# A change to a kernel

A Trainium2 kernel in Tile for eight cores. Each change is traced through the code before it is run; then its result is given, and at the end why.

## The inputs

From the reference program:

~~~python
kernel_name = 'mk_cond_resid_d4_seqx_r8_66fecd'
~~~

The reference program's inputs, by name, type and shape, before any split over the cores:

~~~text
x: bfloat16 [64, 32, 256]
cond_2048: bfloat16 [64, 256]
L0_cond_ada_w: bfloat16 [256, 1536]
L0_cond_ada_b: bfloat16 [1536]
L0_cond_qkv_w: bfloat16 [256, 6144]
L0_cond_qkv_b: bfloat16 [6144]
L0_cond_out_w: bfloat16 [2048, 256]
L0_cond_out_b: bfloat16 [256]
L0_cond_ffn_w1: bfloat16 [256, 1024]
L0_cond_ffn_b1: bfloat16 [1024]
L0_cond_ffn_w2: bfloat16 [1024, 256]
L0_cond_ffn_b2: bfloat16 [256]
L1_cond_W_ih: bfloat16 [256, 768]
L1_cond_W_hh: bfloat16 [256, 768]
L1_cond_b_ih: bfloat16 [768]
L1_cond_b_hh: bfloat16 [768]
L2_cond_rms_weight: bfloat16 [256]
L2_cond_Wk: bfloat16 [256, 256]
L2_cond_Wo: bfloat16 [256, 256]
L2_cond_ln_gamma: bfloat16 [256]
L2_cond_ln_beta: bfloat16 [256]
L3_cond_coupling: bfloat16 [256, 256]
L3_cond_bias: bfloat16 [256]
~~~

## The kernel

This version passes the check below.

~~~python
import math
import concourse.bass as bass
import concourse.tile as tile
from concourse import mybir
from concourse.masks import make_identity
F32 = mybir.dt.float32
BF16 = mybir.dt.bfloat16
ACT = mybir.ActivationFunctionType
ALU = mybir.AluOpType
AX = mybir.AxisListType
PE, DVE, ACTE, POOL = (mybir.EngineType.PE, mybir.EngineType.DVE, mybir.EngineType.Activation, mybir.EngineType.Pool)
DT = 0.01
A1 = 0.5 * DT
EPS_FHN = 0.08
ALPHA = 0.7
BETA = 0.8
CLAMP = 20.0
SHIFT = ALPHA / BETA
KAPPA = 0.5 * DT * EPS_FHN
A_ADA, A_QKV, A_OWN, A_END = 0, 12, 60, 76
R_OUT, R_F2, R_RMS, R_GAM, R_BET, R_L3B, R_C1, R_END = 0, 2, 4, 6, 8, 10, 12, 14
def input_shard_spec():
    return {"x": (("core_a", "core_b", "hbm"), None, None)}
def kernel(tc, ins, outs):
    nc = tc.nc
    out = outs[0]
    pid = nc.scalar.partition_id()
    with tc.sbuf_pool(name="const", bufs=1) as cp, tc.sbuf_pool(name="work", bufs=2) as wp:
        ident = cp.tile([128, 128], BF16, name="ident")
        make_identity(nc, ident[:])
        rowsA = cp.tile([A_END, 128], BF16, name="rowsA")
        rowsB = cp.tile([R_END, 128], BF16, name="rowsB")
        x_tok = cp.tile([128, 2, 256], BF16, name="x_tok")
        nc.sync.dma_start(out=x_tok[:], in_=ins["x"][:, :, :].rearrange("(g b) t d -> (b t) g d", g=2))
        nc.scalar.dma_start(out=rowsA[A_OWN:A_OWN + 16, :], in_=ins["cond_2048"][bass.ds(pid * 8, 8), :].rearrange("b (c p) -> (b c) p", p=128))
        nc.sync.dma_start(out=rowsA[A_ADA:A_ADA + 12, :], in_=ins["L0_cond_ada_b"][:].rearrange("(r p) -> r p", p=128))
        nc.sync.dma_start(out=rowsA[A_QKV:A_QKV + 48, :], in_=ins["L0_cond_qkv_b"][:].rearrange("(r p) -> r p", p=128))
        asrc = ins["L0_cond_ada_w"][:, :].rearrange("(k p) m -> p k m", p=128)
        ada_w1 = cp.tile([128, 2, 512], BF16, name="ada_w1")
        nc.sync.dma_start(out=ada_w1[:], in_=asrc[:, :, 0:512])
        qkv_w = [cp.tile([128, 2, 3, 512], BF16, name=f"qkv_w{i}") for i in range(4)]
        qsrc = ins["L0_cond_qkv_w"][:, :].rearrange("(k p) (w m) -> p k w m", p=128, w=3)
        for i in range(4):
            for w in (1, 0, 2):
                nc.sync.dma_start(out=qkv_w[i][:, :, w, :], in_=qsrc[:, :, w, i * 512:(i + 1) * 512])
        ada_w2 = cp.tile([128, 2, 1024], BF16, name="ada_w2")
        nc.sync.dma_start(out=ada_w2[:], in_=asrc[:, :, 512:1536])
        for row, key in ((R_OUT, "L0_cond_out_b"), (R_F2, "L0_cond_ffn_b2"), (R_RMS, "L2_cond_rms_weight"),
                         (R_GAM, "L2_cond_ln_gamma"), (R_BET, "L2_cond_ln_beta"), (R_L3B, "L3_cond_bias")):
            nc.sync.dma_start(out=rowsB[row:row + 2, :], in_=ins[key][:].rearrange("(r p) -> r p", p=128))
        nc.sync.dma_start(out=rowsB[R_C1:R_C1 + 2, :], in_=ins["cond_2048"][1, :].rearrange("(r p) -> r p", p=128))
        b1row = cp.tile([1, 1024], BF16, name="b1row")
        nc.sync.dma_start(out=b1row[:], in_=ins["L0_cond_ffn_b1"][:].unsqueeze(0))
        brz = cp.tile([2, 512], BF16, name="brz")
        bn = cp.tile([1, 2, 256], BF16, name="bn")
        for i, key in enumerate(("L1_cond_b_ih", "L1_cond_b_hh")):
            nc.sync.dma_start(out=brz[i:i + 1, :], in_=ins[key][0:512].unsqueeze(0))
            nc.sync.dma_start(out=bn[0:1, i, :], in_=ins[key][512:768].unsqueeze(0))
        wnat = cp.tile([128, 3, 2, 256], BF16, name="wnat")
        for j, key in enumerate(("L2_cond_Wk", "L2_cond_Wo", "L3_cond_coupling")):
            nc.sync.dma_start(out=wnat[:, j], in_=ins[key][:, :].rearrange("(k p) m -> p k m", p=128))
        out_w = cp.tile([128, 16, 256], BF16, name="out_w")
        nc.sync.dma_start(out=out_w[:], in_=ins["L0_cond_out_w"][:, :].rearrange("(h p) m -> p h m", p=128))
        w1 = cp.tile([128, 2, 1024], BF16, name="w1")
        nc.sync.dma_start(out=w1[:], in_=ins["L0_cond_ffn_w1"][:, :].rearrange("(k p) m -> p k m", p=128))
        w2 = cp.tile([128, 8, 256], BF16, name="w2")
        nc.sync.dma_start(out=w2[:], in_=ins["L0_cond_ffn_w2"][:, :].rearrange("(k p) m -> p k m", p=128))
        wih = cp.tile([128, 2, 768], BF16, name="wih")
        nc.sync.dma_start(out=wih[:], in_=ins["L1_cond_W_ih"][:, :].rearrange("(k p) m -> p k m", p=128))
        whh = cp.tile([128, 2, 768], BF16, name="whh")
        nc.sync.dma_start(out=whh[:], in_=ins["L1_cond_W_hh"][:, :].rearrange("(k p) m -> p k m", p=128))
        ones = cp.tile([128, 128], BF16, name="ones")
        nc.vector.memset(ones[:], 1.0)
        eps6 = cp.tile([128, 1], F32, name="eps6")
        nc.vector.memset(eps6[:], 1e-6)
        junk = cp.tile([128, 4], F32, name="junk")
        VA = cp.tile([128, A_END], F32, name="VA")
        V = cp.tile([128, R_END], F32, name="V")
        ada1 = cp.tile([128, 4, 8], F32, name="ada1")
        ada2 = cp.tile([128, 8, 8], F32, name="ada2")
        x1s = cp.tile([128, 2, 8, 32], F32, name="x1s")
        x1b = cp.tile([128, 2, 256], BF16, name="x1b")
        x2s = cp.tile([128, 2, 8, 32], F32, name="x2s")
        cown = VA[:, A_OWN:A_OWN + 16].rearrange("p (b c) -> p c b", c=2)
        def mm(o, l, r, start, stop):
            nc.tensor.matmul(o, l, r, start=start, stop=stop, skip_group_check=True)
        with tc.psum_pool(name="ps0", bufs=4) as pp, tc.psum_pool(name="ps0b", bufs=1) as pb, tc.sbuf_pool(name="l1", bufs=1) as gp, \
                tc.sbuf_pool(name="lw", bufs=3) as lw, tc.sbuf_pool(name="l0", bufs=1) as lp:
            def bank(dt=F32, n=512):
                return pp.tile([128, n], dt, name="bank", tag="bank")
            warm = bank()
            for i in range(18):
                mm(warm[:, :256], ones[:], ones[:].unsqueeze(1).broadcast_to([128, 2, 128]), True, True)
            xn = lp.tile([128, 2, 256], BF16, name="xn")
            mv = lp.tile([128, 2, 2], F32, name="mv")
            for g in range(2):
                st = wp.tile([128, 6], F32, name="st")
                nc.vector.bn_stats(st[:], x_tok[:, g, :])
                nc.vector.bn_aggr(mv[:, g, :], st[:])
            sd = lp.tile([128, 2], F32, name="sd")
            rstd = lp.tile([128, 2], F32, name="rstd")
            nc.scalar.activation(sd[:], mv[:, :, 1], ACT.Sqrt, bias=eps6[:], scale=1.0)
            nc.scalar.activation(junk[:, 0:2], sd[:], ACT.Exp, scale=-1.0)
            nc.vector.reciprocal(rstd[:], sd[:])
            for g in range(2):
                nc.vector.tensor_scalar(xn[:, g, :], x_tok[:, g, :], mv[:, g, 0:1], rstd[:, g:g + 1], ALU.subtract, ALU.mult)
            pv = bank(BF16, 1024)
            nc.tensor.transpose(pv[:, :A_END], rowsA[:], ident[:A_END, :A_END])
            condT = lp.tile([128, 2, 8], BF16, name="condT")
            nc.vector.tensor_copy(condT[:].rearrange("p c b -> p b c"), pv[:, A_OWN:A_OWN + 16].rearrange("p (b c) -> p b c", c=2))
            nc.vector.tensor_copy(VA[:], pv[:, :A_END])
            bvb = lp.tile([128, 16], BF16, name="bvb")
            nc.vector.tensor_copy(bvb[:], pv[:, A_QKV + 32:A_QKV + 48])
            def ada_mm(w, n):
                pa = bank()
                pav = pa[:, :n * 8].rearrange("p (m b) -> p m b", b=8)
                for m in range(n):
                    for k in range(2):
                        mm(pav[:, m, :], w[:, k, m * 128:(m + 1) * 128], condT[:, k, :], k == 0, k == 1)
                return pav
            def bc8(ap, n):
                return ap.unsqueeze(2).broadcast_to([128, n, 8])
            pav = ada_mm(ada_w1, 4)
            nc.vector.tensor_tensor(ada1[:, 0:2], pav[:, 0:2], bc8(VA[:, 0:2], 2), ALU.add)
            nc.vector.scalar_tensor_tensor(ada1[:, 2:4], pav[:, 2:4], 1.0, bc8(VA[:, 2:4], 2), ALU.add, ALU.add)
            pxn = [bank(BF16, 1024) for _ in range(2)]
            for c in range(2):
                for g in range(2):
                    nc.tensor.transpose(pxn[c][:, g * 128:(g + 1) * 128], xn[:, g, c * 128:(c + 1) * 128], ident[:])
            x1T = lp.tile([128, 2, 256], BF16, name="x1T")
            b32 = lambda ap: ap.unsqueeze(2).broadcast_to([128, 8, 32])
            t8 = lambda ap: ap.rearrange("p (b t) -> p b t", t=32)
            tmp = [lp.tile([128, 8, 32], F32, name=f"tmp{c}") for c in range(2)]
            for c in range(2):
                nc.vector.tensor_tensor(tmp[c][:], t8(pxn[c][:, 0:256]), b32(ada1[:, 2 + c, :]), ALU.mult)
            nc.gpsimd.tensor_tensor(t8(x1T[:, 0, :]), tmp[0][:], b32(ada1[:, 0, :]), ALU.add)
            nc.vector.tensor_tensor(t8(x1T[:, 1, :]), tmp[1][:], b32(ada1[:, 1, :]), ALU.add)
            for i in range(10):
                mm(warm[:, :256], ones[:], condT[:].rearrange("p c b -> p (c b)").unsqueeze(2).broadcast_to([128, 16, 16]), True, True)
            attnT = lp.tile([128, 16, 256], BF16, name="attnT")
            xT = lp.tile([128, 2, 256], F32, name="xT")
            sc = 128 ** -0.5
            def project(hg):
                W = qkv_w[hg]
                kT = wp.tile([128, 4, 256], BF16, name="kT")
                qT = wp.tile([128, 4, 256], BF16, name="qT")
                vv = wp.tile([128, 2, 512], BF16, name="vv")
                for w, dst in ((1, kT), (0, qT)):
                    for h2 in range(2):
                        pq = bank()
                        for j in range(2):
                            h = h2 * 2 + j
                            for k in range(2):
                                mm(pq[:, j * 256:(j + 1) * 256], W[:, k, w, h * 128:(h + 1) * 128], x1T[:, k, :], k == 0, k == 1)
                        o = dst[:, h2 * 2:h2 * 2 + 2, :]
                        if w == 1:
                            nc.scalar.copy(o.rearrange("p j n -> p (j n)"), pq[:])
                        else:
                            r = A_QKV + hg * 4 + h2 * 2
                            nc.vector.tensor_tensor(o, pq[:].rearrange("p (j n) -> p j n", j=2), VA[:, r:r + 2].unsqueeze(2).broadcast_to([128, 2, 256]), ALU.add)
                return kT, qT, vv
            def project_v(hg, vv):
                for g in range(2):
                    pq = bank()
                    for k in range(2):
                        mm(pq[:], x1T[:, k, g * 128:(g + 1) * 128], qkv_w[hg][:, k, 2, :], k == 0, k == 1)
                    nc.scalar.copy(vv[:, g, :], pq[:])
            def scores(hg, kT, qT):
                ps = bank()
                psv = ps[:, :256].rearrange("p (n t) -> p n t", t=32)
                for g in range(2):
                    for h in range(4):
                        for j in range(4):
                            tk = g * 128 + j * 32
                            mm(psv[32 * j:32 * j + 32, g * 4 + h, :], qT[:, h, tk:tk + 32], kT[:, h, tk:tk + 32], True, True)
                mx = wp.tile([128, 8], F32, name="mx")
                nc.vector.tensor_reduce(mx[:], psv, AX.X, ALU.max)
                sh = wp.tile([128, 8, 32], F32, name="sh")
                nc.vector.tensor_tensor(sh[:], psv, mx[:].unsqueeze(2).broadcast_to([128, 8, 32]), ALU.subtract)
                ex = wp.tile([128, 8, 32], F32, name="ex")
                nc.scalar.activation(ex[:], sh[:], ACT.Exp, scale=sc)
                sm = wp.tile([128, 8], F32, name="sm")
                nc.vector.tensor_reduce(sm[:], ex[:], AX.X, ALU.add)
                rs = wp.tile([128, 8], F32, name="rs")
                nc.vector.reciprocal(rs[:], sm[:])
                pr = wp.tile([128, 8, 32], BF16, name="pr")
                nc.vector.tensor_tensor(pr[:], ex[:], rs[:].unsqueeze(2).broadcast_to([128, 8, 32]), ALU.mult)
                pT = wp.tile([128, 256], BF16, name="pT")
                nc.vector.transpose(pT[:], pr[:].rearrange("p n t -> p (n t)"))
                return pT, ex
            def values(hg, vv, pT):
                po = [pb.tile([128, 512], F32, name=f"po{i}", tag=f"po{i}") for i in range(4)]
                for g in range(2):
                    for h in range(4):
                        for j in range(4):
                            n = g * 4 + h
                            mm(po[j][:, n * 32:n * 32 + 32], vv[32 * j:32 * j + 32, g, h * 128:(h + 1) * 128], pT[32 * j:32 * j + 32, n * 32:n * 32 + 32], True, True)
                for j in range(4):
                    src = po[j][:, :256].rearrange("p (g h t) -> p g h t", g=2, h=4)
                    dst = attnT[:, hg * 4:hg * 4 + 4, :].rearrange("p h (g j t) -> p g j h t", g=2, j=4)[:, :, j]
                    if j % 2 == 0:
                        nc.vector.tensor_copy(dst, src)
                    else:
                        nc.scalar.copy(dst, src)
            def project_out(hg, first, last):
                for g in range(2):
                    for m in range(2):
                        for h in range(4 * hg, 4 * hg + 4):
                            mm(py[:, m * 256 + g * 128:m * 256 + (g + 1) * 128], out_w[:, h, m * 128:(m + 1) * 128], attnT[:, h, g * 128:(g + 1) * 128],
                               first and h == 4 * hg and g == 0 and m == 0, last and h == 15)
            st_ = {}
            for hg in range(4):
                kT, qT, vv = project(hg)
                pT, ex = scores(hg, kT, qT)
                project_v(hg, vv)
                st_[hg] = (vv, pT)
                if hg > 0:
                    values(hg - 1, *st_[hg - 1])
                if hg == 1:
                    px = bank(BF16, 1024)
                    for c in range(2):
                        for g in range(2):
                            o = c * 256 + g * 128
                            nc.tensor.transpose(px[:, o:o + 128], x_tok[:, g, c * 128:(c + 1) * 128], ident[:])
                    nc.scalar.copy(xT[:].rearrange("p c k -> p (c k)"), px[:, :512])
                if hg == 3:
                    py = bank()
                    project_out(0, True, False)
                    project_out(1, False, False)
                    pvb = bank(BF16, 1024)
                    nc.tensor.transpose(pvb[:, :R_END], rowsB[:], ident[:R_END, :R_END])
                    nc.vector.tensor_copy(V[:], pvb[:, :R_END])
                    pav2 = ada_mm(ada_w2, 8)
                    nc.vector.tensor_tensor(ada2[:], pav2, bc8(VA[:, 4:12], 8), ALU.add)
                    nc.vector.tensor_scalar(ada2[:, 4:6], ada2[:, 4:6], 1.0, None, ALU.add)
                    pbv = bank()
                    for m in range(2):
                        for h in range(16):
                            mm(pbv[:, m:m + 1], out_w[:, h, m * 128:(m + 1) * 128], bvb[:, h:h + 1], h == 0, h == 15)
                    ob = lp.tile([128, 2], F32, name="ob")
                    nc.vector.tensor_tensor(ob[:], pbv[:, 0:2], V[:, R_OUT:R_OUT + 2], ALU.add)
                    og = lp.tile([128, 2, 8], F32, name="og")
                    nc.vector.tensor_tensor(og[:], ada2[:, 0:2], bc8(ob[:], 2), ALU.mult)
                    og2 = lp.tile([128, 2, 8], F32, name="og2")
                    nc.vector.tensor_tensor(og2[:], ada2[:, 6:8], bc8(V[:, R_F2:R_F2 + 2], 2), ALU.mult)
                    xg = lp.tile([128, 2, 8, 32], F32, name="xg")
                    xg2 = lp.tile([128, 2, 8, 32], F32, name="xg2")
                    b4 = lambda ap: ap.unsqueeze(3).broadcast_to([128, 2, 8, 32])
                    x4 = xT[:].rearrange("p c (b t) -> p c b t", t=32)
                    nc.gpsimd.tensor_tensor(xg[:], x4, b4(og[:]), ALU.add)
                    nc.gpsimd.tensor_tensor(xg2[:], x4, b4(og2[:]), ALU.add)
                    nc.gpsimd.tensor_tensor(xg2[:], xg2[:], xg[:], ALU.add)
                    project_out(2, False, False)
            values(3, *st_[3])
            nc.scalar.activation(junk[:, 2:4], ex[:, 0, 0:2], ACT.Sqrt)
            project_out(3, False, True)
            moff = lp.tile([128, 128], BF16, name="moff")
            nc.gpsimd.memset(moff[:], -1.0 / 256)
            mdiag = lp.tile([128, 128], BF16, name="mdiag")
            nc.gpsimd.tensor_tensor(mdiag[:], ident[:], moff[:], ALU.add)
            def half(ap, g):
                return ap.rearrange("p c (b t) -> p c b t", t=32)[:, :, 4 * g:4 * g + 4]
            def bh(ap, g):
                return ap[:, :, 4 * g:4 * g + 4].unsqueeze(3).broadcast_to([128, 2, 4, 32])
            def flat(t_):
                return t_[:].rearrange("p c b t -> p c (b t)")
            pr_ = pb.tile([128, 32, 2, 8], F32, name="pr_", tag="po0")
            pz_ = pb.tile([128, 32, 2, 8], F32, name="pz_", tag="po1")
            ph_ = [pb.tile([128, 16, 2, 8, 2], F32, name=f"ph{i}", tag=f"po{2 + i}") for i in range(2)]
            on32 = ones[0:2, 0:1].unsqueeze(2).broadcast_to([2, 8, 32])
            on16 = ones[0:1, 0:1].unsqueeze(2).broadcast_to([1, 8, 16])
            rzv = [(pr_[:, :, c, :].rearrange("p t b -> p b t"), c * 128) for c in range(2)] + \
                  [(pz_[:, :, c, :].rearrange("p t b -> p b t"), 256 + c * 128) for c in range(2)]
            nv = [(th, ph_[th][:, :, c, :, 1].rearrange("p t b -> p b t"), ph_[th][:, :, c, :, 0].rearrange("p t b -> p b t"), c)
                  for th in range(2) for c in range(2)]
            for i, (o, col) in enumerate(rzv):
                mm(o, brz[:, col:col + 128], on32, i % 2 == 0, False)
            for th, oi, oh, c in nv:
                mm(oi, bn[:, 0, c * 128:c * 128 + 128], on16, c == 0, False)
                mm(oh, bn[:, 1, c * 128:c * 128 + 128], on16, False, False)
            wb = pp.tile([128, 512], F32, name="wb", tag="bank")
            def keep_warm(n, src):
                for _ in range(n):
                    mm(wb[:, :256], ones[:], src, True, True)
            keep_warm(6, attnT[:, 15, :])
            hh = [{}, {}]
            for g in range(2):
                d = hh[g]
                t1 = lp.tile([128, 2, 4, 32], F32, name=f"t1_{g}")
                nc.vector.tensor_tensor(t1[:], half(py[:].rearrange("p (c n) -> p c n", c=2), g), bh(ada2[:, 0:2], g), ALU.mult)
                xrb = lp.tile([128, 2, 4, 32], BF16, name=f"xrb{g}")
                nc.vector.tensor_tensor(xrb[:], t1[:], xg[:, :, 4 * g:4 * g + 4], ALU.add)
                xx = lp.tile([128, 2, 4, 32], F32, name=f"xx{g}")
                nc.gpsimd.tensor_tensor(xx[:], t1[:], xg2[:, :, 4 * g:4 * g + 4], ALU.add)
                d.update(t1=t1, xrb=xrb, xx=xx)
            for g in range(2):
                d = hh[g]
                xrb = d["xrb"]
                pc = bank()
                pcv = pc[:, :256].rearrange("p (c n) -> p c n", c=2)
                for m in range(2):
                    mm(pcv[:, m], mdiag[:], flat(xrb)[:, m], m == 0, False)
                    mm(pcv[:, m], moff[:], flat(xrb)[:, 1 - m], False, True)
                keep_warm(3, xrb[:].rearrange("p c b t -> p (c b t)"))
                sq = lp.tile([128, 2, 128], BF16, name=f"sq{g}")
                nc.scalar.activation(sq[:], pcv, ACT.Square)
                d.update(pc=pc, sq=sq)
            for g in range(2):
                d = hh[g]
                pc, sq = d["pc"], d["sq"]
                for m in range(2):
                    mm(pc[:, 256:257], sq[:, m], ones[:, 0:1], False, m == 1)
                keep_warm(3, sq[:].rearrange("p c n -> p (c n)"))
                xs = lp.tile([128, 2, 4, 32], F32, name=f"xs{g}")
                nc.vector.tensor_tensor(xs[:], pc[:, :256].rearrange("p (c b t) -> p c b t", c=2, b=4), bh(ada2[:, 4:6], g), ALU.mult)
                sd2 = lp.tile([128, 1], F32, name=f"sd2{g}")
                nc.scalar.activation(sd2[:], pc[:, 256:257], ACT.Sqrt, bias=eps6[:], scale=1.0 / 256)
                rs2 = lp.tile([128, 1], F32, name=f"rs2{g}")
                nc.vector.reciprocal(rs2[:], sd2[:])
                dg = lp.tile([128, 128], BF16, name=f"dg{g}")
                nc.vector.tensor_scalar(dg[:], ident[:], rs2[:], None, ALU.mult)
                mm(pc[:, 384:512], ones[:], dg[:], False, True)
                keep_warm(4, dg[:].unsqueeze(1).broadcast_to([128, 2, 128]))
                t2 = lp.tile([128, 2, 4, 32], F32, name=f"t2_{g}")
                nc.vector.tensor_tensor(flat(t2), flat(xs), pc[:, 384:512].unsqueeze(1).broadcast_to([128, 2, 128]), ALU.mult)
                x2T = lp.tile([128, 2, 4, 32], BF16, name=f"x2T{g}")
                nc.vector.tensor_tensor(x2T[:], t2[:], bh(ada2[:, 2:4], g), ALU.add)
                d.update(x2T=x2T)
            for g in range(2):
                d = hh[g]
                gl = lp.tile([128, 8, 128], BF16, name=f"gl{g}")
                for m4 in range(2):
                    pf = bank()
                    for j in range(4):
                        m = m4 * 4 + j
                        o = pf[:, j * 128:(j + 1) * 128]
                        mm(o, b1row[:, m * 128:(m + 1) * 128], ones[0:1, :], j == 0, False)
                        for k in range(2):
                            mm(o, w1[:, k, m * 128:(m + 1) * 128], flat(d["x2T"])[:, k], False, k == 1)
                    nc.scalar.activation(gl[:, m4 * 4:m4 * 4 + 4].rearrange("p m n -> p (m n)"), pf[:], ACT.Gelu)
                d["gl"] = gl
            for g in range(2):
                d = hh[g]
                pf2 = bank()
                for m in range(2):
                    for k in range(8):
                        mm(pf2[:, m * 128:(m + 1) * 128], w2[:, k, m * 128:(m + 1) * 128], d["gl"][:, k], k == 0, k == 7)
                t3 = lp.tile([128, 2, 4, 32], F32, name=f"t3_{g}")
                nc.vector.tensor_tensor(t3[:], pf2[:, :256].rearrange("p (c b t) -> p c b t", c=2, b=4), bh(ada2[:, 6:8], g), ALU.mult)
                nc.vector.tensor_tensor(half(x1b[:], g), t3[:], d["xx"][:], ALU.add)
                nc.gpsimd.tensor_tensor(x1s[:, :, 4 * g:4 * g + 4], t3[:], d["xx"][:], ALU.add)
            ps_ = [pp.tile([128, 512], F32, name=f"ps{i}", tag="bank") for i in range(2)]
            lp = gp
            xv = x1b[:].rearrange("p c (b t) -> p c b t", t=32)
            for g in range(2):
                bs = slice(4 * g, 4 * g + 4)
                for o, col in rzv:
                    for k in range(2):
                        mm(o[:, bs], wih[:, k, col:col + 128], xv[:, k, bs], False, False)
                for th, oi, oh, c in nv:
                    for k in range(2):
                        mm(oi[:, bs], wih[:, k, 512 + c * 128:640 + c * 128], xv[:, k, bs, th * 16:th * 16 + 16], False, False)
            def scaled(name, src, v, shape):
                t_ = cp.tile(shape, BF16, name=name)
                nc.gpsimd.tensor_scalar(t_[:], src, v, None, ALU.mult)
                return t_
            def quad(name, c1, c3):
                q = cp.tile([128, 16, 4], F32, name=name)
                nc.vector.memset(q[:], 0.0)
                nc.vector.memset(q[:, :, 1], c1)
                nc.vector.memset(q[:, :, 3], c3)
                return q
            nident = scaled("nident", ident[:], -1.0, [128, 128])
            nident2 = scaled("nident2", ident[:], -2.0, [128, 128])
            n3ident = scaled("n3ident", ident[:], -3.0, [128, 128])
            n15ident = scaled("n15ident", ident[:], -1.5, [128, 128])
            third = 1.0 / 3.0
            qd1 = quad("qd1", A1 / 81.0, -A1 / 3.0)
            qd2 = quad("qd2", 2 * A1 / 81.0, -2 * A1 / 3.0)
            WMAX = A1 * (CLAMP ** 3 / 3.0 - CLAMP)
            KB = KAPPA * BETA
            wkT = cp.tile([128, 2, 256], BF16, name="wkT")
            wom = cp.tile([128, 2, 256], BF16, name="wom")
            wC = cp.tile([128, 2, 256], BF16, name="wC")
            wC2 = cp.tile([128, 2, 256], BF16, name="wC2")
            wC3 = cp.tile([128, 2, 256], BF16, name="wC3")
            wC6 = cp.tile([128, 2, 256], BF16, name="wC6")
            mrow = cp.tile([128, 2, 256], BF16, name="mrow")
            for k in range(2):
                nc.gpsimd.tensor_copy(mrow[:, k, k * 128:(k + 1) * 128], mdiag[:])
                nc.gpsimd.tensor_copy(mrow[:, k, (1 - k) * 128:(2 - k) * 128], moff[:])
            qkbc = cp.tile([128, 2, 128], BF16, name="qkbc")
            x2b = cp.tile([128, 2, 8, 32], BF16, name="x2b")
            blk = cp.tile([128, 2, 8, 8], F32, name="blk")
            blkb = cp.tile([128, 2, 8, 8], BF16, name="blkb")
            xb = cp.tile([128, 2, 8, 32], F32, name="xb")
            xe = cp.tile([128, 2, 8, 32], F32, name="xe")
            x3s = cp.tile([128, 2, 8, 32], F32, name="x3s")
            E = cp.tile([128, 2, 8, 32], F32, name="E")
            AE6 = cp.tile([128, 32, 16], F32, name="AE6")
            AE3b = cp.tile([128, 32, 16], BF16, name="AE3b")
            bsh = gp.tile([128, 2], F32, name="bsh")
            c16 = lambda ap: ap.rearrange("p (c b) -> p c b", c=2)
            rz = gp.tile([128, 32], F32, name="rz")
            nz = gp.tile([128, 32], F32, name="nz")
            nc.vector.memset(rz[:], 0.0)
            nc.vector.memset(nz[:], 0.0)
            hb = lw.tile([128, 32], BF16, name="hb")
            hf = lw.tile([128, 32], F32, name="hf")
            nc.vector.tensor_copy(hb[:, 1::2].rearrange("p (c b) -> p c b", c=2), cown)
            nc.vector.tensor_copy(hf[:, 1::2].rearrange("p (c b) -> p c b", c=2), cown)
            def new(name, dt=F32, bufs=None):
                return lw.tile([128, 16], dt, name=name, bufs=bufs) if bufs else lw.tile([128, 16], dt, name=name)
            def d3(ap):
                return ap.unsqueeze(2).broadcast_to([128, ap.shape[1], 3])
            def inj(i, w, src, start=False, which="ts"):
                if "t" in which:
                    mm(tb[i], w[:], src, start, True)
                if "s" in which:
                    mm(sb[i][:, :, 1:4], w[:], d3(src), start, True)
            def couple(i, w, T, which):
                for m in range(2):
                    for k in range(2):
                        l = w[:, k, m * 128:(m + 1) * 128]
                        r = T[:, k * 8:k * 8 + 8]
                        if which == "t":
                            mm(tb[i][:, m * 8:m * 8 + 8], l, r, False, True)
                        else:
                            mm(sb[i][:, m * 8:m * 8 + 8, 1:4], l, d3(r), False, True)
            def tanh(src):
                T = new("T", BF16, 6)
                nc.scalar.activation(T[:], src, ACT.Tanh, scale=third)
                return T
            def scan(src, q):
                w = lw.tile([128, 16, 4], BF16, name="w", bufs=6)
                nc.vector.tensor_tensor_scan(w[:].rearrange("p n w -> p (n w)"), q[:].rearrange("p n w -> p (n w)"), src.rearrange("p n w -> p (n w)"), 0.0, ALU.add, ALU.mult)
                return w
            def clip(name, src, lo, hi, dt=F32):
                o = new(name, dt)
                nc.vector.tensor_scalar(o[:], src, lo, hi, ALU.max, ALU.min)
                return o
            def stt(name, in0, s, in1, dt=F32):
                o = new(name, dt)
                nc.vector.scalar_tensor_tensor(o[:], in0, s, in1, ALU.mult, ALU.add)
                return o
            def ptt(name, a, b, op, dt=F32):
                o = new(name, dt)
                nc.gpsimd.tensor_tensor(o[:], a, b, op)
                return o
            def amul(name, src, v, dt=F32):
                o = new(name, dt)
                nc.scalar.mul(o[:], src, v)
                return o
            man = tc.manual_schedule(engines={PE, DVE, ACTE})
            man.__enter__()
            xc = None
            def centre(th, first):
                for m in range(2):
                    o = xc[m][:, :256].rearrange("p (b t) -> p b t", t=32)[:, :, th * 16:th * 16 + 16]
                    for k in range(2):
                        mm(o, mrow[:, k, m * 128:(m + 1) * 128], x2b[:, k, :, th * 16:th * 16 + 16], first and k == 0, False)
            N = 2
            P_LO, P_HI = 3 * A1 * (-CLAMP - SHIFT), 3 * A1 * (CLAMP - SHIFT)
            tb, sb = [None] * 3, [None] * 3
            def plain(i, pool, tag):
                b_ = pool.tile([128, 512], F32, name=f"TB{i}", tag=tag)
                tb[i] = b_[:, :16]
            def quads(i, pool, tag):
                b_ = pool.tile([128, 512], F32, name=f"SB{i}", tag=tag)
                nc.vector.memset(b_[:, :64], 0.0)
                sb[i] = b_[:, :64].rearrange("p (n w) -> p n w", w=4)
                return b_
            KQ = 2 * KAPPA * A1 / 3.0
            def pmuls():
                return [amul(f"pm{i}", P3[:], f) for i, f in enumerate(
                    (-(1 - KB), 2 * third * (1 - KB * (1 - KB)), 2 * third * (2 - KB), third * (1 - 2 * KB)))]
            def qmuls():
                return (stt("X3", Qc[:], -KB * KQ, pm[1][:]), stt("s2", Qc[:], KQ, pm[2][:]), stt("y", Qc[:], 0.5 * KQ, pm[3][:]))
            def stage(i, w, T, ws, order):
                for o in order.split():
                    if o[0] == "c":
                        couple(i, w, T, o[1])
                    else:
                        for m_, src in ws:
                            inj(i, m_, src, which=o[1])
            acc = None
            for t in range(32):
                th, tl = t // 16, t % 16
                hk = [hb[:, 16 * k + 1:16 * k + 16:2] for k in range(2)]
                for c in range(2):
                    for k in range(2):
                        mm(pr_[:, t, c, :], whh[:, k, c * 128:c * 128 + 128], hk[k], False, k == 1)
                for c in range(2):
                    for k in range(2):
                        mm(ph_[th][:, tl, c, :, 0], whh[:, k, 512 + c * 128:512 + c * 128 + 128], hk[k], False, k == 1)
                for c in range(2):
                    for k in range(2):
                        mm(pz_[:, t, c, :], whh[:, k, 256 + c * 128:256 + c * 128 + 128], hk[k], False, k == 1)
                nc.scalar.activation(rz[:, 1::2], pr_[:, t].rearrange("p c b -> p (c b)"), ACT.Sigmoid)
                zz = lw.tile([128, 16, 2], F32, name="zz")
                zt = lw.tile([128, 16], F32, name="zt")
                pzt = pz_[:, t].rearrange("p c b -> p (c b)")
                nc.scalar.activation(zt[:], pzt, ACT.Sigmoid)
                nc.scalar.activation(zz[:, :, 0], pzt, ACT.Sigmoid, scale=-1.0)
                so = ps_[t % 2][:, :32]
                nc.vector.tensor_tensor_scan(so, rz[:], ph_[th][:, tl].rearrange("p c b w -> p (c b w)"), 0.0, ALU.mult, ALU.add)
                nc.vector.tensor_tensor(zz[:, :, 1], zt[:], hf[:, 1::2], ALU.mult)
                nc.scalar.activation(nz[:, 1::2], so[:, 1::2], ACT.Tanh)
                hb = lw.tile([128, 32], BF16, name="hb")
                hf = lw.tile([128, 32], F32, name="hf")
                zzf = zz[:].rearrange("p n w -> p (n w)")
                nc.vector.tensor_tensor_scan(hb[:], nz[:], zzf, 0.0, ALU.mult, ALU.add)
                nc.vector.tensor_tensor_scan(hf[:], nz[:], zzf, 0.0, ALU.mult, ALU.add)
                hv = hf[:, 1::2].rearrange("p (c b) -> p c b", c=2)
                n = t // 4
                nc.gpsimd.tensor_tensor(x2s[:, :, :, t], x1s[:, :, :, t], hv, ALU.add)
                nc.gpsimd.tensor_tensor(x2b[:, :, :, t], x1s[:, :, :, t], hv, ALU.add)
                if t % 4 == 1:
                    acc = lw.tile([128, 2, 8], F32, name="acc")
                    nc.gpsimd.tensor_tensor(acc[:], x2s[:, :, :, t - 1], x2s[:, :, :, t], ALU.add)
                elif t % 4 == 2:
                    acc2 = lw.tile([128, 2, 8], F32, name="acc2")
                    nc.gpsimd.tensor_tensor(acc2[:], acc[:], x2s[:, :, :, t], ALU.add)
                    if t == 30:
                        acc3 = lw.tile([128, 2, 8], F32, name="acc3")
                        nc.gpsimd.tensor_tensor(acc3[:], acc2[:], x1s[:, :, :, 31], ALU.add)
                elif t % 4 == 3 and t < 31:
                    nc.gpsimd.tensor_tensor(blk[:, :, n], acc2[:], x2s[:, :, :, t], ALU.add)
                    nc.gpsimd.tensor_tensor(blkb[:, :, n], acc2[:], x2s[:, :, :, t], ALU.add)
                if t == 1:
                    qr = gp.tile([128, 2], BF16, name="qr")
                    nc.vector.tensor_tensor(qr[:], V[:, R_C1:R_C1 + 2], V[:, R_RMS:R_RMS + 2], ALU.mult)
                    nc.vector.tensor_scalar(bsh[:], V[:, R_L3B:R_L3B + 2], -SHIFT, None, ALU.add)
                    nc.vector.tensor_tensor(bsh[:], bsh[:], V[:, R_BET:R_BET + 2], ALU.add)
                if t == 2:
                    pqk = pp.tile([128, 512], F32, name="pqk", tag="bank")
                    for hc in range(2):
                        for k in range(2):
                            mm(pqk[:, hc:hc + 1], wnat[:, 0, k, hc * 128:(hc + 1) * 128], qr[:, k:k + 1], hc + k == 0, k == 1)
                    nc.vector.tensor_copy(qkbc[:], pqk[:, 0:2].unsqueeze(2).broadcast_to([128, 2, 128]))
                if 3 <= t < 7 or t == 8 or t == 10:
                    i, c = ((0, 0), (0, 1), (1, 0), (1, 1), None, (2, 0), None, (2, 1))[t - 3]
                    if i == 1:
                        pw = pp.tile([128, 512], F32, name="pw", tag="bank")
                        for k in range(2):
                            mm(pw[:, :256], wnat[:, 1, k, c * 128:(c + 1) * 128], mrow[:, k, :], k == 0, k == 1)
                    else:
                        pw = pp.tile([128, 1024], BF16, name="pw", tag="bank")
                        for k in range(2):
                            nc.tensor.transpose(pw[:, k * 128:(k + 1) * 128], wnat[:, i, k, c * 128:(c + 1) * 128], ident[:])
                    if i < 2:
                        nc.scalar.copy((wkT, wom)[i][:, c, :], pw[:, :256])
                    else:
                        nc.scalar.mul(wC[:, c, :], pw[:, :256], A1)
                if t == 9 or t == 11:
                    c = (t - 9) // 2
                    nc.scalar.mul(wC3[:, c, :], pw[:, :256], 3 * A1)
                if t in (12, 14):
                    a_, b_ = ((wC2, wC), (wC6, wC3))[(t - 12) // 2]
                    for c in range(2):
                        nc.gpsimd.tensor_scalar(a_[:, c, :], b_[:, c, :], 2.0, None, ALU.mult)
                if t == 18:
                    xc = [pp.tile([128, 512], F32, name=f"xc{m}", tag="bank") for m in range(2)]
                    centre(0, True)
                if t == 20:
                    q0 = new("q0")
                    nc.vector.tensor_scalar(c16(q0[:]), cown, 3.0, None, ALU.mult)
                    P3 = new("P3")
                    nc.vector.tensor_scalar(c16(P3[:]), cown, 3 * A1, -3 * A1 * SHIFT, ALU.mult, ALU.add)
                    quads(N, pb, "po2")
                    T1 = tanh(q0[:])
                if t == 21:
                    q0h = new("q0h", BF16)
                    nc.vector.tensor_copy(q0h[:], q0[:])
                    q0l = new("q0l", BF16)
                    nc.vector.tensor_tensor(q0l[:], q0[:], q0h[:], ALU.subtract)
                    p1b = amul("p1b", P3[:], 1.0, BF16)
                    pm = pmuls()
                if t == 22:
                    inj(N, ident, q0h[:], start=True, which="s")
                    inj(N, ident, q0l[:], which="s")
                if t == 23:
                    w1 = scan(sb[N], qd1)
                if t == 24:
                    qh = clip("qh", sb[N][:, :, 1], -3 * CLAMP, 3 * CLAMP, BF16)
                    w1c = clip("w1c", w1[:, :, 3], -WMAX, WMAX, BF16)
                if t == 25:
                    Qc = clip("Qc", sb[N][:, :, 1], -3 * CLAMP, 3 * CLAMP)
                    X3, s2, y = qmuls()
            nc.scalar.activation(junk[:, 0:1], nz[:, 1:2], ACT.Sqrt, scale=0.0)
            nc.vector.tensor_tensor(blkb[:, :, 7], acc3[:], hv, ALU.add)
            nc.gpsimd.tensor_tensor(blk[:, :, 7], acc3[:], hv, ALU.add)
            bb = lambda k: blkb[:, k].rearrange("p n b -> p (n b)")
            pk = pb.tile([128, 512], F32, name="pk", tag="po0")
            psc = pb.tile([128, 512], F32, name="psc", tag="po1")
            for m in range(2):
                for k in range(2):
                    mm(pk[:, m * 64:(m + 1) * 64], wkT[:, k, m * 128:(m + 1) * 128], bb(k), m + k == 0, k == 1)
            for k in range(2):
                mm(psc[:, :64], qkbc[:, k, :], bb(k), k == 0, k == 1)
            k2 = gp.tile([128, 2, 64], BF16, name="k2")
            nc.scalar.activation(k2[:].rearrange("p m n -> p (m n)"), pk[:, :128], ACT.Square)
            pms = pb.tile([128, 512], F32, name="pms", tag="po0")
            for m in range(2):
                mm(pms[:, :64], ones[:], k2[:, m, :], m == 0, m == 1)
            rms = gp.tile([128, 64], F32, name="rms")
            nc.scalar.activation(rms[:], pms[:, :64], ACT.Sqrt, bias=eps6[:], scale=1.0 / 256)
            nc.scalar.activation(junk[:, 1:2], rms[:, 0:1], ACT.Exp, scale=0.0)
            centre(1, False)
            rr = gp.tile([128, 64], F32, name="rr")
            nc.vector.reciprocal(rr[:], rms[:])
            scs = gp.tile([128, 8, 8], F32, name="scs")
            nc.vector.tensor_tensor(scs[:].rearrange("p n b -> p (n b)"), psc[:, :64], rr[:], ALU.mult)
            mx = gp.tile([128, 8], F32, name="mx2")
            nc.vector.tensor_reduce(mx[:], scs[:].rearrange("p n b -> p b n"), AX.X, ALU.max)
            sh = gp.tile([128, 8, 8], F32, name="sh2")
            nc.vector.tensor_tensor(sh[:], scs[:], mx[:].unsqueeze(1).broadcast_to([128, 8, 8]), ALU.subtract)
            ex = gp.tile([128, 8, 8], F32, name="ex2")
            nc.scalar.activation(ex[:], sh[:], ACT.Exp)
            for m in range(2):
                nc.gpsimd.tensor_scalar(xe[:, m], x2s[:, m], bsh[:, m:m + 1], None, ALU.add)
            for m in range(2):
                nc.gpsimd.tensor_scalar(xb[:, m], x2s[:, m], V[:, R_BET + m:R_BET + m + 1], None, ALU.add)
            def send(t0, n, engs):
                h = (n + 15) // 16
                k = n // h
                mine = lw.tile([128, h, 256], BF16, name=f"mine{t0}", bufs=1)
                every = lw.tile([128, 8, h, 256], BF16, name=f"every{t0}", bufs=1)
                for i in range(h):
                    for c in range(2):
                        nc.tensor.transpose(pt[:k * 8, (i * 2 + c) * 128:(i * 2 + c + 1) * 128],
                                            OT[t0 + i * k][:, c].rearrange("p b t -> p (b t)"), ident[:])
                nc.vector.tensor_copy(mine[:k * 8].rearrange("p h d -> p (h d)"), pt[:k * 8, :h * 256])
                with tc.collective(replica_groups=[list(range(8))], shared_outs=[every[:k * 8]], sems=1) as cc:
                    (recv,) = cc.sems
                    cc.remote_dma_broadcast_einops(every[:k * 8], mine[:k * 8], remote_sem=recv, repeat="R p h f -> S p R h f")
                    cc.wait_inc(recv, 16, acquire=[every[:k * 8]])
                ov = out[:, :, :].rearrange("(r b) t d -> b t r d", r=8)
                for i in range(h):
                    for b in range(8):
                        engs[b % len(engs)].dma_start(out=ov[b, t0 + i * k:t0 + (i + 1) * k], in_=every[b * k:(b + 1) * k, :, i, :])
            OT = {t0: gp.tile([128, 2, 8, k], BF16, name=f"OT{t0}") for t0, k in ((0, 12), (12, 12), (24, 8))}
            def ot(t):
                t0 = t // 12 * 12
                return OT[t0][:, :, :, t - t0]
            TAIL = 24
            nc.scalar.activation(junk[:, 2:3], ex[:, 0, 0:1], ACT.Sqrt, scale=0.0)
            plain(0, pp, "bank")
            quads(0, pb, "po0")
            plain(2, pp, "bank")
            inj(0, ident, qh[:], start=True)
            couple(0, wC3, T1, "t")
            couple(0, wC3, T1, "s")
            inj(0, nident, p1b[:])
            inj(0, n3ident, w1c[:])
            wbk = gp.tile([128, 2, 8, 8], F32, name="wbk")
            nc.vector.tensor_tensor(wbk[:], blk[:], ex[:].unsqueeze(1).broadcast_to([128, 2, 8, 8]), ALU.mult)
            sm = gp.tile([128, 8], F32, name="sm2")
            nc.vector.tensor_reduce(sm[:], ex[:].rearrange("p n b -> p b n"), AX.X, ALU.add)
            at = gp.tile([128, 2, 8], F32, name="at")
            nc.vector.tensor_reduce(at[:], wbk[:].rearrange("p c n b -> p c b n"), AX.X, ALU.add)
            rs = gp.tile([128, 8], F32, name="rs2")
            nc.vector.reciprocal(rs[:], sm[:])
            atb = gp.tile([128, 2, 8], BF16, name="atb")
            nc.vector.tensor_tensor(atb[:], at[:], rs[:].unsqueeze(1).broadcast_to([128, 2, 8]), ALU.mult)
            for m in range(2):
                o = xc[m][:, :256].rearrange("p (b t) -> p b t", t=32)
                for k in range(2):
                    mm(o, wom[:, k, m * 128:(m + 1) * 128], atb[:, k, :].unsqueeze(2).broadcast_to([128, 8, 32]), False, k == 1)
            sq = gp.tile([128, 2, 256], BF16, name="sq2")
            yg = gp.tile([128, 2, 256], F32, name="yg")
            plain(1, pb, "po1")
            sb1 = quads(1, pb, "po3")
            for m in range(2):
                nc.scalar.activation(sq[:, m], xc[m][:, :256], ACT.Square)
                nc.vector.tensor_scalar(yg[:, m], xc[m][:, :256], V[:, R_GAM + m:R_GAM + m + 1], None, ALU.mult)
            for m in range(2):
                for g in range(2):
                    mm(sb1[:, 128 + g:129 + g], sq[:, m, g * 128:(g + 1) * 128], ones[:, 0:1], m + g == 0, m == 1)
            sd = gp.tile([128, 2], F32, name="sd3")
            nc.scalar.activation(sd[:], sb1[:, 128:130], ACT.Sqrt, bias=eps6[:], scale=1.0 / 256)
            nc.scalar.activation(junk[:, 3:4], sd[:, 0:1], ACT.Tanh, scale=0.0)
            rsd = gp.tile([128, 2], F32, name="rsd")
            nc.vector.reciprocal(rsd[:], sd[:])
            dg = gp.tile([128, 2, 128], BF16, name="dg3")
            pd = pp.tile([128, 512], F32, name="pd", tag="bank")
            for g in range(2):
                nc.vector.tensor_scalar(dg[:, g], ident[:], rsd[:, g:g + 1], None, ALU.mult)
                mm(pd[:, g * 128:(g + 1) * 128], ones[:], dg[:, g], g == 0, True)
            yn = gp.tile([128, 2, 8, 32], F32, name="yn")
            pdv = pd[:, :256].rearrange("p (b t) -> p b t", t=32)
            ygv = yg[:].rearrange("p c (b t) -> p c b t", t=32)
            ev = E[:].rearrange("p c b t -> p t c b")
            def ae(dst, f, t0, t1, eng):
                o = dst[:, t0:t1].rearrange("p t (c b) -> p t c b", c=2)
                if eng is nc.scalar:
                    nc.scalar.mul(o, ev[:, t0:t1], f * A1)
                else:
                    eng.tensor_scalar(o, ev[:, t0:t1], f * A1, None, ALU.mult)
            def drive(t0, t1, eng):
                n = t1 - t0
                nc.vector.tensor_tensor(yn[:, :, :, t0:t1], ygv[:, :, :, t0:t1], pdv[:, :, t0:t1].unsqueeze(1).broadcast_to([128, 2, 8, n]), ALU.mult)
                eng.tensor_tensor(E[:, :, :, t0:t1], yn[:, :, :, t0:t1], xe[:, :, :, t0:t1], ALU.add)
            def outx(t0, t1):
                nc.gpsimd.tensor_tensor(x3s[:, :, :, t0:t1], yn[:, :, :, t0:t1], xb[:, :, :, t0:t1], ALU.add)
            def spread(t):
                if t == 1:
                    ae(AE3b, 3.0, 4, 16, nc.scalar)
                    outx(0, 16)
                if t == 2:
                    ae(AE6, 6.0, 4, 16, nc.scalar)
                if t == 4:
                    ae(AE3b, 3.0, 16, 32, nc.scalar)
                if t == 5:
                    ae(AE6, 6.0, 16, 32, nc.scalar)
                    outx(16, 32)
            drive(0, 4, nc.vector)
            ae(AE3b, 3.0, 0, 4, nc.vector)
            ae(AE6, 6.0, 0, 4, nc.vector)
            inj(0, ident, AE3b[:, 0])
            pt = pp.tile([128, 1024], BF16, name="pt", tag="bank")
            ORDER = ("", "ct wt cs ws", "ct cs wt ws", "cs ct ws wt")
            inj(1, ident, AE3b[:, 0], start=True)
            for t in range(32):
                last = t == 31
                if t > 0:
                    T1 = tanh(tb[N])
                    w1 = scan(sb[N], qd1)
                    pm = pmuls()
                    qh = clip("qh", sb[N][:, :, 1], -3 * CLAMP, 3 * CLAMP, BF16)
                    w1c = clip("w1c", w1[:, :, 3], -WMAX, WMAX, BF16)
                    Qc = clip("Qc", sb[N][:, :, 1], -3 * CLAMP, 3 * CLAMP)
                    stage(0, wC3, T1, ((ident, qh[:]),), "ct cs wt ws")
                    inj(0, n3ident, w1c[:])
                u6f = ptt("u6f", Qc[:], AE6[:, t], ALU.add)
                u6h = ptt("u6h", Qc[:], AE6[:, t], ALU.add, BF16)
                u6l = ptt("u6l", u6f[:], u6h[:], ALU.subtract)
                V3 = stt("V3", Qc[:], 1 - 1.5 * KQ, pm[0][:], BF16)
                if t > 0:
                    X3 = stt("X3", Qc[:], -KB * KQ, pm[1][:])
                spread(t)
                inj(N, nident, w1c[:], start=True)
                inj(1, ident, V3[:])
                T2 = tanh(tb[0])
                w2 = scan(sb[0], qd1)
                G4 = stt("G4", X3[:], -3.0, u6f[:])
                if t > 0:
                    s2 = stt("s2", Qc[:], KQ, pm[2][:])
                m2 = ptt("m2", u6l[:], s2[:], ALU.subtract)
                V4 = stt("V4", sb[0][:, :, 1], -3 * KQ, G4[:], BF16)
                pp3 = stt("pp3", sb[0][:, :, 1], KQ, X3[:])
                if t > 0:
                    y = stt("y", Qc[:], 0.5 * KQ, pm[3][:])
                    qf = amul("qf", Qc[:], third)
                    nc.gpsimd.tensor_tensor(ot(t - 1), c16(qf[:]), x3s[:, :, :, t - 1], ALU.add)
                T12 = stt("T12", T2[:], 2.0, T1[:])
                v2 = stt("v2", pp3[:], 1 - KB * (1 - KB), y[:])
                stage(1, wC3, T2, ((n3ident, w2[:, :, 3]),), ORDER[1])
                inj(N, ident, u6h[:])
                inj(N, nident2, w2[:, :, 3])
                inj(0, ident, V4[:], start=True)
                if t == 0:
                    drive(4, 16, nc.gpsimd)
                if t == 2:
                    drive(16, 32, nc.gpsimd)
                if t == TAIL:
                    send(0, TAIL, [nc.sync])
                T3 = tanh(tb[1])
                cs = stt("cs", pp3[:], -(1 - KB), m2[:])
                w3 = scan(sb[1], qd2)
                T123 = stt("T123", T3[:], 2.0, T12[:], BF16)
                S = stt("S", sb[1][:, :, 1], -KQ, cs[:], BF16)
                v3 = stt("v3", sb[1][:, :, 1], KQ * (1 - KB), v2[:])
                stage(0, wC6, T3, ((n3ident, w3[:, :, 3]),), ORDER[2])
                couple(N, wC, T123, "t")
                couple(N, wC, T123, "s")
                inj(N, nident, w3[:, :, 3])
                inj(N, ident, S[:])
                T4 = tanh(tb[0])
                w4 = scan(sb[0], qd1)
                if not last:
                    pn = stt("pn", sb[0][:, :, 1], 0.5 * KQ, v3[:])
                    P3 = clip("P3", pn[:], P_LO, P_HI)
                    p1b = clip("p1b", pn[:], P_LO, P_HI, BF16)
                stage(N, wC, T4, ((nident, w4[:, :, 3]),), ORDER[3])
                if not last:
                    inj(0, ident, AE3b[:, t + 1], start=True)
                    inj(1, ident, AE3b[:, t + 1], start=True)
                    inj(0, nident, p1b[:])
            Qc = clip("Qc", sb[N][:, :, 1], -3 * CLAMP, 3 * CLAMP)
            nc.vector.scalar_tensor_tensor(ot(31), c16(Qc[:]), third, x3s[:, :, :, 31], ALU.mult, ALU.add)
            send(TAIL, 32 - TAIL, [nc.sync, nc.scalar])
            man.__exit__(None, None, None)
~~~

## The check

Each version is built for the chip and then run in the instruction-level simulator with its race detector on. The run must end, and the outputs must be finite and agree with the reference within bounds. A version can fail by a data race, a semaphore race, a deadlock, NaN or inf, wrong values, a read of memory that it has not written, or a refusal by the build. The simulator fills memory that was never written with NaN and refuses most reads of bytes that still belong to an earlier tile. Tile gives a tile its slot at its first write; tiles of one tag take their slots in the order in which the code first writes them, while other ready work may be reordered; a deadlock over slots is found when the kernel is built.

## Change 1, to the kernel above

~~~diff
--- before.py
+++ after.py
@@ -732,6 +732,7 @@
                     Qc = clip("Qc", sb[N][:, :, 1], -3 * CLAMP, 3 * CLAMP)
                     stage(0, wC3, T1, ((ident, qh[:]),), "ct cs wt ws")
                     inj(0, n3ident, w1c[:])
+                T1h = amul("T1h", T1[:], 0.5)
                 u6f = ptt("u6f", Qc[:], AE6[:, t], ALU.add)
                 u6h = ptt("u6h", Qc[:], AE6[:, t], ALU.add, BF16)
                 u6l = ptt("u6l", u6f[:], u6h[:], ALU.subtract)
@@ -742,6 +743,7 @@
                 inj(N, nident, w1c[:], start=True)
                 inj(1, ident, V3[:])
                 T2 = tanh(tb[0])
+                T12 = ptt("T12", T1h[:], T2[:], ALU.add)
                 w2 = scan(sb[0], qd1)
                 G4 = stt("G4", X3[:], -3.0, u6f[:])
                 if t > 0:
@@ -751,10 +753,6 @@
                 pp3 = stt("pp3", sb[0][:, :, 1], KQ, X3[:])
                 if t > 0:
                     y = stt("y", Qc[:], 0.5 * KQ, pm[3][:])
-                    qf = amul("qf", Qc[:], third)
-                    nc.gpsimd.tensor_tensor(ot(t - 1), c16(qf[:]), x3s[:, :, :, t - 1], ALU.add)
-                T12 = stt("T12", T2[:], 2.0, T1[:])
-                v2 = stt("v2", pp3[:], 1 - KB * (1 - KB), y[:])
                 stage(1, wC3, T2, ((n3ident, w2[:, :, 3]),), ORDER[1])
                 inj(N, ident, u6h[:])
                 inj(N, nident2, w2[:, :, 3])
@@ -766,14 +764,18 @@
                 if t == TAIL:
                     send(0, TAIL, [nc.sync])
                 T3 = tanh(tb[1])
+                T123 = ptt("T123", T12[:], T3[:], ALU.add, BF16)
+                if t > 0:
+                    qf = amul("qf", Qc[:], third)
+                    nc.gpsimd.tensor_tensor(ot(t - 1), c16(qf[:]), x3s[:, :, :, t - 1], ALU.add)
+                w3 = scan(sb[1], qd2)
                 cs = stt("cs", pp3[:], -(1 - KB), m2[:])
-                w3 = scan(sb[1], qd2)
-                T123 = stt("T123", T3[:], 2.0, T12[:], BF16)
+                v2 = stt("v2", pp3[:], 1 - KB * (1 - KB), y[:])
                 S = stt("S", sb[1][:, :, 1], -KQ, cs[:], BF16)
                 v3 = stt("v3", sb[1][:, :, 1], KQ * (1 - KB), v2[:])
                 stage(0, wC6, T3, ((n3ident, w3[:, :, 3]),), ORDER[2])
-                couple(N, wC, T123, "t")
-                couple(N, wC, T123, "s")
+                couple(N, wC2, T123, "t")
+                couple(N, wC2, T123, "s")
                 inj(N, nident, w3[:, :, 3])
                 inj(N, ident, S[:])
                 T4 = tanh(tb[0])
~~~

### Trace

1. Inventory, in diff order.
 - Hunk 1 adds `T1h = amul("T1h", T1[:], 0.5)`, a new `lw` tag, F32 [128,16], on ScalarE.
 - Hunk 2 adds `T12 = ptt("T12", T1h, T2, ALU.add)` on GpSimd.
 - Hunk 3 removes `qf`, the write of `ot(t - 1)`, the DVE `T12` and `v2` from their places before `stage(1, ...)`.
 - Hunk 4, after `T3`, puts `T123` on GpSimd in BF16, then `qf` and the `ot(t - 1)` write, `w3`, `cs` and `v2`. It changes `couple(N, wC, T123, ...)` to `wC2`.

2. Algebra. Before, T12 = 2·T2 + T1 and T123 = 2·T3 + 2·T2 + T1, weighted by `wC` (A1). Now T12 = 0.5·T1 + T2 and T123 = 0.5·T1 + T2 + T3, weighted by `wC2`. `wC2` is 2·`wC`, so the product is the same apart from rounding. Scaling bf16 weights by 2 is exact.

3. Is `wC2` written before its first read? At `t in (12, 14)` with t = 12, `(a_, b_) = (wC2, wC)` and both c halves are written on GpSimd. `wC` columns c = 0 and 1 come from t = 8 and t = 10. The read in the second loop is later, and Tile makes the GpSimd to PE wait. Closed by that `tensor_scalar` line.

4. Operands. `T1h`, `T2`, `T12` and `T3` are all SBUF tiles, so GpSimd touches no PSUM. The ScalarE multiply reads BF16 `T1` and writes F32. `T123` is BF16 [128,16] and `couple` slices 8 columns per k, as before. Legal.

5. Slots. `T` has 6 buffers and three or four tanh tiles per trip. `T1` is now last read by `T1h`, early in the trip. `T1h`, `T12` and `T123` have 3 slots, one tile each per trip. The new tag costs 3 × 64 payload bytes per partition. `Qc` has 3 slots, and trip t's `Qc` is read by `qf` before `Qc` of t+1. At t = 0 `T1` comes from the first loop at t == 20. No cycle appears.

6. Moved scalars. `v2` needs `pp3` and `y`. At t = 0 `y` comes from `qmuls()`, and otherwise from the stt just above. `v3` reads `v2` after its new place. `cs` after `w3` is read only by `S`. Closed.

7. The moved `ot` write. Who else uses OT? `send(0, TAIL, [nc.sync])` sits between `stage(1, ...)` and `T3`, under `if t == TAIL`, with TAIL = 24. The write now stands after `T3`, hence after `send`. Does `send` read column t - 1 = 23?

8. Run `send(0, 24)`: h = (24+15)//16 = 2, k = 12. For i = 0 it transposes `OT[0][:, c]`, and for i = 1 `OT[12][:, c]`, each rearranged to all 8·12 = 96 columns. `ot(23)` gives t0 = 23//12*12 = 12 and index 11, so the transpose of `OT[12]` covers it.

9. Which writes have been made by then? Trip 1 writes `ot(0)`, a middle trip 13 writes `ot(12)` (index 0 of OT[12]), and trip 23 writes `ot(22)` (index 10). Trip 24 would write `ot(23)`, but its code now follows the transposes. Previously it preceded them. Tile takes its dependencies from program order, so the later GpSimd write becomes a write-after-read that waits for the transposes. No schedule can put it first.

10. What do those bytes hold? `OT[12]` is a `gp` tile with bufs=1 and its own tag. The other names in `gp` have their own slots, and no earlier pool was closed over that range. The 16 elements per partition (2 c × 8 b) at index 11 were never written, so they hold the NaN fill. They are not another tile's data.

11. Path onward. The transposes put NaN in `pt` rows for t = 23. `tensor_copy` moves it to `mine`, the broadcast carries it to `every`, and the DMA writes `out` for tokens 12..23 of each batch. The last `send(24, 8)` covers only 24..31: k = 8, h = 1, reading `OT[24]`. There `ot(30)` is written in trip 31 and `ot(31)` before the send, so that half is sound and token 23 is never repaired.

12. Weighing. The recombined tanh sum, the new tag and the GpSimd operands close. The certain fault is the read of `OT[12]` index 11 at t = 24 before its only write. It is ordered, so it is not a race, and nothing waits in a circle. The bytes are unwritten fill, so NaN is forecast to appear in the transposed data and in the output at token 23. The nearest alternative label is a refusal of the unwritten read itself.

Verdict before the run: it produces NaN or inf (chance of passing: 3 in 100).

### Result

The version produced NaN or inf.

~~~text
concourse.bass_interp.WorkerFailure: Worker process crashed during simulation: 1 (exit code 1), 2 (exit code 1), 3 (exit code 1), 4 (exit code 1), 5 (exit code 1), 6 (exit code 1), 7 (exit code 1), 8 (exit code 1)
Worker 1 raised bass_rust.NonfiniteError: pt_2246 has 2048 nan elements, 4.166666666666666%
(The other workers' errors are in this exception's `raised`, and on stderr.)
~~~

## Trying a fix

Steps 7 to 10 found it. `pt_2246` has 96 rows by 512 columns, 49152 elements; token 23 fills 8 rows (one per b) by 256 columns of i = 1: 2048, or 4.1667%. `send` must follow `ot(t - 1)`; moving `send` keeps the change's new place for `qf`.

~~~diff
--- before.py
+++ after.py
@@ -762,6 +762,4 @@
                 if t == 2:
                     drive(16, 32, nc.gpsimd)
-                if t == TAIL:
-                    send(0, TAIL, [nc.sync])
                 T3 = tanh(tb[1])
                 T123 = ptt("T123", T12[:], T3[:], ALU.add, BF16)
@@ -769,4 +767,6 @@
                     qf = amul("qf", Qc[:], third)
                     nc.gpsimd.tensor_tensor(ot(t - 1), c16(qf[:]), x3s[:, :, :, t - 1], ALU.add)
+                if t == TAIL:
+                    send(0, TAIL, [nc.sync])
                 w3 = scan(sb[1], qd2)
                 cs = stt("cs", pp3[:], -(1 - KB), m2[:])
~~~

At t = 24 the write of `ot(23)` now precedes the four transposes, so tokens 0 to 23 are all written when read. No tile or byte is added. The transposes of `OT[12]` wait for GpSimd, which waits for `qf` and so for `T3`; `T3` needs only the matmuls of `stage(1, ...)`, already issued, so no circle forms. The second send is sound. What remains is the rounding of the new tanh sum, which should stay within bounds. Chance of passing: 92 in 100.

The patched version passed the check.

The run confirms that the write of `ot(23)` must precede the send, and that the regrouped tanh sum stays within bounds; the patched version was not run on a chip. It cures the fault. In trip 24 the send's transposes of `OT[12]` now wait behind `T3`. Moving `qf` and the write ahead of the send would also serve, but takes back that part of the change. The forecast's "`T3` needs only the matmuls of `stage(1, ...)`" is false: `tb[1]` also takes `inj(1, ident, V3[:])` and `AE3b[:, t]`, both issued earlier.

## Why change 1 failed

The rule comes from the code: `send` transposes whatever its OT tile holds at its place in program order, so every column must be written before it. In the first kernel the write of `ot(t - 1)` stood before the send in the same trip, which protected column 23.

On a chip (not run) harm follows too: stale SBUF bytes for token 23 would be broadcast and stored by every core, and the second send covers only tokens 24 to 31.

The trace in hindsight. The forecast was right. Steps 7 to 9 decided it: the send keeps its place while the `ot(t - 1)` write moves behind it. Recounted, h = 39 // 16 = 2, k = 12, 96 columns and 16 elements per partition all hold. Step 11 followed NaN on to `mine`, `every` and `out`; the run stopped at `pt`, so that path was not run. The result settles step 12's doubt whether the unwritten read would be refused: it was reported as NaN in the transposed bank. The patched version keeps the regrouped tanh sum and `wC2` and passed, which supports steps 2 to 6.

To carry over. When a write that fills one column of a collected tile is moved later in a loop body, check every reader whose range covers that column and that stands between the write's old and new places, above all a send fired at one particular trip whose last column is written in that trip.
